# Gated cross-attention and quantised SwiGLU feed-forward block with index reordering

A Trainium2 kernel in Tile, and a series of changes to it. Each change is traced through the code, then its result is given.

The first stage walks 64 steps, eight per batch, and runs scores, probability transposes, weighted values and normalisation with lags of 0 to 3, while weight preparation and the next batch's projections are spread over the slots of the same steps. The reordered fp8-grid inputs of the feed-forward pass through the DRAM tiles `scr_x`, which `store` writes and `gather_x` reads by index. The second stage runs 16 row tiles in a software pipeline whose PE, DVE, ACT and Pool instructions are kept in program order by `InOrder`; the last batch's remaining steps sit in `behind_heads`, one per trip. Tile inserts the semaphores between writers and readers and hands out the slots of each tag. Grid values are stored multiplied by 120, so a product of two of them is brought back by `UNIT` = 1/14400.

## The inputs

The reference program's inputs, by name, type and shape:

~~~text
x: float32 [8, 256, 512]
ctx_2048: float32 [8, 256, 512]
mask_BxSxS2_ff0: float32 [8, 256, 256]
g_xattn: float32 [1]
g_ffn: float32 [1]
L0_xattn_wq: float32 [512, 512]
L0_xattn_bq: float32 [512]
L0_xattn_wk: float32 [512, 512]
L0_xattn_bk: float32 [512]
L0_xattn_wv: float32 [512, 512]
L0_xattn_bv: float32 [512]
L0_xattn_wo: float32 [512, 512]
L0_xattn_bo: float32 [512]
L0_ffn_w_gate: float32 [1408, 512]
L0_ffn_w_up: float32 [1408, 512]
L0_ffn_w_down: float32 [512, 1408]
L0_ffn_up_reorder_index: int32 [512]
L0_ffn_down_reorder_index: int32 [1408]
~~~

## The kernel

This version passes the check below.

~~~python
from contextlib import ExitStack
from functools import partial
import concourse.bass as bass
import concourse.tile as tile
from concourse import mybir
from concourse.masks import make_identity
from concourse._compat import with_exitstack
F32 = mybir.dt.float32
BF16 = mybir.dt.bfloat16
FP8 = mybir.dt.float8e4
I32 = mybir.dt.int32
U32 = mybir.dt.uint32
AF = mybir.ActivationFunctionType
ALU = mybir.AluOpType
AX = mybir.AxisListType
PSUM = bass.MemoryType.PSUM
DRAM = bass.MemoryType.DRAM
P = 128
MAGIC = 12582912.0
LN_EPS = 1e-5
Q_EPS = 1e-8
R127 = 1.0 / 127.0
R448 = 1.0 / 448.0
F8_MAX = 240.0
UNIT = 1.0 / (F8_MAX / 2) ** 2
class InOrder:
    def __init__(self, tc, engine):
        self.tc, self.engine = tc, engine
    def __getattr__(self, name):
        method = getattr(self.engine, name)
        def issue(*args, **kwargs):
            return self.tc.keep_in_program_order(method(*args, **kwargs))
        return issue
@with_exitstack
def tile_flamingo_block(
    ctx: ExitStack,
    tc: tile.TileContext,
    x: bass.AP,
    cond: bass.AP,
    mask: bass.AP,
    g_xattn: bass.AP,
    g_ffn: bass.AP,
    wq: bass.AP,
    bq: bass.AP,
    wk: bass.AP,
    bk: bass.AP,
    wv: bass.AP,
    bv: bass.AP,
    wo: bass.AP,
    bo: bass.AP,
    w_gate: bass.AP,
    w_up: bass.AP,
    w_down: bass.AP,
    up_idx: bass.AP,
    down_idx: bass.AP,
    out: bass.AP,
):
    nc = tc.nc
    B, S, C = x.shape
    L = cond.shape[1]
    I = w_gate.shape[0]
    H = 16
    D = C // H
    KC = C // P
    IC = I // P
    TPB = S // P
    LC = L // P
    NT = B * TPB
    HPC = P // D
    NP = H // 2
    PPC = HPC // 2
    ISD = float(1.0 / (D ** 0.5))
    ICH = [(s, min(512, I - s)) for s in range(0, I, 512)]
    xf = x.rearrange("b s c -> (b s) c")
    of = out.rearrange("b s c -> (b s) c")
    const = ctx.enter_context(tc.tile_pool(name="const", bufs=1))
    dram = ctx.enter_context(tc.tile_pool(name="dram", bufs=1, space=DRAM))
    def ctile(shape, name, dt=F32):
        return const.tile(shape, dt, tag=name, name=name)
    x_sb = ctile([P, NT, C], "x_sb")
    def load_x(b):
        nc.sync.dma_start(
            x_sb[:, b * TPB : (b + 1) * TPB, :], x[b].rearrange("(t p) c -> p t c", p=P)
        )
    gate = ctile([P, 2], "gate")
    nc.scalar.dma_start(gate[:, 0:1], g_xattn.partition_broadcast(P))
    nc.scalar.dma_start(gate[:, 1:2], g_ffn.partition_broadcast(P))
    d_i = ctile([P, IC], "d_i", I32)
    nc.scalar.dma_start(d_i, down_idx.rearrange("(k p) -> p k", p=P))
    u_i = ctile([P, KC], "u_i", I32)
    nc.scalar.dma_start(u_i, up_idx.rearrange("(k p) -> p k", p=P))
    bq_c = ctile([P, KC], "bq_c")
    nc.scalar.dma_start(bq_c, bq.rearrange("(k p) -> p k", p=P))
    bk_c = ctile([P, KC], "bk_c")
    nc.scalar.dma_start(bk_c, bk.rearrange("(k p) -> p k", p=P))
    bv_b = ctile([P, C], "bv_b")
    nc.scalar.dma_start(bv_b, bv.partition_broadcast(P))
    bo_b = ctile([P, C], "bo_b")
    nc.scalar.dma_start(bo_b, bo.partition_broadcast(P))
    ident = ctile([P, P], "ident")
    make_identity(nc, ident)
    ident_b = ctile([P, P], "ident_b", BF16)
    nc.vector.tensor_copy(ident_b, ident)
    zeros = ctile([P, IC], "zeros", BF16)
    nc.vector.memset(zeros, 0.0)
    one_b = ctile([P, 1], "one_b", BF16)
    nc.vector.memset(one_b, 1.0)
    dd_i = ctile([P, IC], "dd_i", I32)
    for k in range(IC):
        nc.gpsimd.indirect_dma_start(
            out=dd_i[:, k : k + 1],
            out_offset=None,
            in_=down_idx.rearrange("(r e) -> r e", e=1),
            in_offset=bass.IndirectOffsetOnAxis(ap=d_i[:, k : k + 1].bitcast(U32), axis=0),
        )
    wT = {n: ctile([P, KC, I], f"{n}T", BF16) for n in ("gate", "up")}
    wdT = ctile([P, IC, C], "wdT", BF16)
    s_w = {n: ctile([P, IC], f"s_{n}") for n in ("gate", "up")}
    s_d = ctile([P, KC], "s_d")
    mu_b = ctile([P, C], "mu_b")
    md_b = ctile([P, I], "md_b", BF16)
    mx2 = ctile([P, NT], "mx2")
    var2 = ctile([P, NT], "var2")
    scr_w = {
        n: dram.tile([C, I], BF16, tag=f"scr_{n}", name=f"scr_{n}") for n in ("gate", "up")
    }
    scr_d = dram.tile([I, C], BF16, tag="scr_d", name="scr_d")
    held_d = [dram.tile([I, 1], BF16, tag=f"held{k}", name=f"held{k}") for k in range(IC)]
    scr_x = [dram.tile([C, S], BF16, tag=f"scr_x{b}", name=f"scr_x{b}") for b in range(B)]
    def fp8_grid(rp, src, rs, dst, n, name, v_bufs=3):
        v = rp.tile([P, n], F32, tag="r_v", name=f"v_{name}", bufs=v_bufs)
        nc.scalar.activation(v, src, AF.Identity, scale=rs)
        a = rp.tile([P, n], FP8, tag="r_a", name=f"a_{name}")
        nc.scalar.activation(a, v, AF.Abs, scale=0.5, saturate=False)
        q = rp.tile([P, n], FP8, tag="r_q", name=f"q_{name}")
        nc.vector.tensor_scalar(q, v, F8_MAX, -F8_MAX, ALU.min, ALU.max, saturate=False)
        nc.vector.scalar_tensor_tensor(dst, a, F8_MAX / 2, q, ALU.max, ALU.mult)
    def scale_of(pool, mx, s, name):
        nc.vector.tensor_scalar(s, mx, R448, None, ALU.mult)
        rs = pool.tile([P, s.shape[-1]], F32, tag="rs", name=f"rs_{name}")
        nc.vector.reciprocal(rs, s)
        return rs
    def int8_scale(pool, mx, s, name):
        nc.vector.tensor_scalar(s, mx, R127, Q_EPS, ALU.mult, ALU.max)
        rs = pool.tile([P, s.shape[-1]], F32, tag="rs8", name=f"rs8_{name}")
        nc.vector.reciprocal(rs, s)
        return rs
    def absmax(dst, src):
        nc.vector.tensor_reduce(dst, src, AX.X, ALU.max, apply_absolute_value=True)
    wp = ctx.enter_context(tc.tile_pool(name="wp", bufs=1))
    rp = ctx.enter_context(tc.tile_pool(name="rp", bufs=2))
    tl = ctx.enter_context(tc.tile_pool(name="tl", bufs=2))
    sm = ctx.enter_context(tc.tile_pool(name="sm", bufs=4))
    ps_h = ctx.enter_context(tc.tile_pool(name="ps_h", bufs=2, space=PSUM))
    ps_m = ctx.enter_context(tc.tile_pool(name="ps_m", bufs=4, space=PSUM))
    scales = {}
    def two_banks(name):
        return ps_h.tile([P, 2, 512], F32, tag="h", name=name)
    def bank(name, dt=F32):
        n = 512 if dt == F32 else 1024
        return ps_m.tile([P, n], dt, tag="m", name=name)
    with ExitStack() as actx:
        ld = actx.enter_context(tc.tile_pool(name="ld", bufs=2))
        kv = actx.enter_context(tc.tile_pool(name="kv", bufs=2))
        at = actx.enter_context(tc.tile_pool(name="at", bufs=2))
        one = actx.enter_context(tc.tile_pool(name="one", bufs=1))
        mv1 = wp.tile([P, NT, 2], F32, tag="mv1", name="mv1")
        rstd1, nmean1, sx, rsx, qa, qb = (
            wp.tile([P, NT], F32, tag=n, name=n)
            for n in ("rstd1", "nmean1", "sx", "rsx", "qa", "qb")
        )
        def norm_stats(t):
            st = sm.tile([P, 6], F32, tag="st", name=f"st1_{t}")
            nc.vector.bn_stats(st, x_sb[:, t, :])
            nc.vector.bn_aggr(mv1[:, t, :], st)
        def norm_rstd(t0, t1):
            ts = slice(t0, t1)
            nc.vector.tensor_scalar(rstd1[:, ts], mv1[:, ts, 1], LN_EPS, None, ALU.add)
            nc.scalar.activation(rstd1[:, ts], rstd1[:, ts], AF.Sqrt)
            nc.vector.reciprocal(rstd1[:, ts], rstd1[:, ts])
            nc.vector.tensor_scalar(nmean1[:, ts], mv1[:, ts, 0], -1.0, None, ALU.mult)
        def norm_max(t):
            xc = rp.tile([P, C], F32, tag="r_v", name=f"xc_{t}", bufs=3)
            nc.scalar.activation(xc, x_sb[:, t, :], AF.Identity, bias=nmean1[:, t : t + 1])
            absmax(sx[:, t : t + 1], xc)
        def norm_scales(t0, t1):
            ts = slice(t0, t1)
            nc.vector.tensor_tensor(sx[:, ts], sx[:, ts], rstd1[:, ts], ALU.mult)
            nc.vector.tensor_scalar(sx[:, ts], sx[:, ts], R127, Q_EPS, ALU.mult, ALU.max)
            nc.vector.reciprocal(rsx[:, ts], sx[:, ts])
            nc.vector.tensor_tensor(qa[:, ts], rsx[:, ts], rstd1[:, ts], ALU.mult)
            nc.vector.tensor_tensor(qb[:, ts], qa[:, ts], nmean1[:, ts], ALU.mult)
        def norm_steps(t0, t1):
            steps = [partial(norm_stats, t) for t in range(t0, t1)]
            steps += [partial(norm_rstd, t0, t1)]
            steps += [partial(norm_max, t) for t in range(t0, t1)]
            return steps + [partial(norm_scales, t0, t1)]
        wT8 = {}
        s8 = {}
        for n, w in (("q", wq), ("o", wo)):
            wT8[n] = wp.tile([P, KC, C], BF16, tag=f"w{n}T", name=f"w{n}T")
            s8[n] = wp.tile([P, KC], F32, tag=f"s_{n}", name=f"s_{n}")
        wTf = {n: wp.tile([P, KC, C], F32, tag=f"w{n}T", name=f"w{n}T") for n in ("k", "v")}
        def load_halves(n, w, tag):
            halves = []
            for i in range(2):
                wr = tl.tile([P, 2, C], F32, tag=tag, name=f"wr_{n}{i}")
                nc.sync.dma_start(
                    wr, w[i * 2 * P : (i + 1) * 2 * P, :].rearrange("(k p) c -> p k c", p=P)
                )
                halves.append(wr)
            return [halves[k // 2][:, k % 2, :] for k in range(KC)]
        def prep_fp32(n, rows):
            for k in range(KC):
                wr = rows[k]
                pt = bank(f"pt_{n}{k}")
                for cc in range(KC):
                    nc.tensor.transpose(
                        pt[:, cc * P : (cc + 1) * P], wr[:, cc * P : (cc + 1) * P], ident
                    )
                nc.scalar.copy(
                    wTf[n][:, :, k * P : (k + 1) * P], pt.rearrange("p (c o) -> p c o", o=P)
                )
        def round_int8(src, rs, dst, name):
            w = rp.tile([P, C], F32, tag="r_v", name=f"ri_{name}", bufs=3)
            nc.vector.tensor_scalar(w, src, rs, MAGIC, ALU.mult, ALU.add)
            nc.vector.tensor_scalar(dst, w, -MAGIC, None, ALU.add)
        def transpose_bf16(src, dst, n, name):
            pt = bank(f"tb_{name}", BF16)
            for k in range(n):
                nc.tensor.transpose(
                    pt[:, k * P : (k + 1) * P], src[:, k * P : (k + 1) * P], ident_b
                )
            nc.any.tensor_copy(dst, pt[:, : n * P].rearrange("p (k o) -> p k o", o=P))
        def load_rows(n, w, tag, bufs):
            tiles = []
            for k in range(KC):
                wr = at.tile([P, C], F32, tag=tag, name=f"wr_{n}{k}", bufs=bufs)
                nc.sync.dma_start(wr, w[k * P : (k + 1) * P, :])
                tiles.append(wr)
            return tiles
        def prep_int8(n, tiles):
            for k, wr in enumerate(tiles):
                sk = s8[n][:, k : k + 1]
                absmax(sk, wr)
                rs = int8_scale(sm, sk, sk, f"w{n}{k}")
                qw = tl.tile([P, C], BF16, tag="q8", name=f"qw_{n}{k}", bufs=4)
                round_int8(wr, rs, qw, f"w{n}{k}")
                transpose_bf16(qw, wT8[n][:, :, k * P : (k + 1) * P], KC, f"w{n}{k}")
        def row_bcast(dst, cols, name):
            n = cols.shape[-1]
            for k0 in range(0, n, 4):
                m = min(4, n - k0)
                pb = bank(f"rb_{name}{k0}")
                for k in range(m):
                    nc.tensor.matmul(
                        pb[:, k * P : (k + 1) * P],
                        cols[:, k0 + k : k0 + k + 1].to_broadcast([P, P]),
                        ident,
                        start=True,
                        stop=True,
                    )
                nc.vector.tensor_copy(dst[:, k0 * P : (k0 + m) * P], pb[:, : m * P])
        def held_up():
            iota = tl.tile([P, C], F32, tag="xm", name="iota", bufs=1)
            nc.gpsimd.iota(
                iota, [[1, C]], base=0, channel_multiplier=0, allow_small_or_imprecise_dtypes=True
            )
            u_f = sm.tile([P, KC], F32, tag="u_f", name="u_f", bufs=1)
            nc.vector.tensor_copy(u_f, u_i)
            pc = bank("count_u")
            for k in range(KC):
                oh = tl.tile([P, C], BF16, tag="q8", name=f"oh_{k}", bufs=4)
                nc.vector.tensor_scalar(oh, iota, u_f[:, k : k + 1], None, ALU.is_equal)
                nc.tensor.matmul(
                    pc, one_b.to_broadcast([P, P]), oh, start=(k == 0), stop=(k == KC - 1)
                )
            nc.vector.tensor_scalar(mu_b, pc, 1.0, None, ALU.min)
        def mark_down(k):
            nc.gpsimd.indirect_dma_start(
                out=held_d[k][:, :],
                out_offset=bass.IndirectOffsetOnAxis(ap=d_i[:, k : k + 1].bitcast(U32), axis=0),
                in_=one_b,
                in_offset=None,
            )
        def held_down():
            rows = one.tile([P, I], BF16, tag="wd", name="held_rows")
            for k in range(IC):
                nc.sync.dma_start(rows[k : k + 1, :], held_d[k].rearrange("c e -> e c"))
            for s0, n in ICH:
                pc = bank(f"count_d{s0}")
                nc.tensor.matmul(
                    pc[:, :n],
                    one_b[:IC].to_broadcast([IC, P]),
                    rows[:IC, s0 : s0 + n],
                    start=True,
                    stop=True,
                )
                nc.vector.tensor_scalar(md_b[:, s0 : s0 + n], pc[:, :n], 1.0, None, ALU.min)
        def behind(steps):
            left = []
            def both(f):
                rest = f()
                while left:
                    left.pop()()
                if rest:
                    left.append(rest)
            return [partial(both, f) for f in steps] + [partial(both, lambda: None)]
        def prep_up(n, w, k):
            wr = ld.tile([P, C], F32, tag="wr", name=f"wr_{n}{k}", bufs=2)
            nc.gpsimd.indirect_dma_start(
                out=wr,
                out_offset=None,
                in_=w,
                in_offset=bass.IndirectOffsetOnAxis(ap=dd_i[:, k : k + 1].bitcast(U32), axis=0),
            )
            nc.gpsimd.tensor_tensor(wr, wr, mu_b, ALU.mult)
            mx = sm.tile([P, 1], F32, tag="mx", name=f"mx_{n}{k}")
            absmax(mx, wr)
            rs = scale_of(sm, mx, s_w[n][:, k : k + 1], f"{n}{k}")
            qw = tl.tile([P, C], BF16, tag="q8", name=f"q_{n}{k}", bufs=4)
            fp8_grid(rp, wr, rs, qw, C, f"{n}{k}")
            return partial(
                transpose_bf16, qw, wT[n][:, :, k * P : (k + 1) * P], KC, f"{n}{k}"
            )
        def gather_up(n):
            nc.sync.dma_start(scr_w[n].rearrange("(k p) i -> p k i", p=P), wT[n])
            for k in range(KC):
                nc.gpsimd.indirect_dma_start(
                    out=wT[n][:, k, :],
                    out_offset=None,
                    in_=scr_w[n][:, :],
                    in_offset=bass.IndirectOffsetOnAxis(ap=u_i[:, k : k + 1].bitcast(U32), axis=0),
                )
        def prep_down(k):
            wr = one.tile([P, I], F32, tag="wd", name=f"wd_{k}")
            nc.sync.dma_start(wr, w_down[k * P : (k + 1) * P, :])
            nc.vector.tensor_tensor(wr, wr, md_b, ALU.mult)
            mx = sm.tile([P, 1], F32, tag="mx", name=f"mx_d{k}")
            absmax(mx, wr)
            rs = scale_of(sm, mx, s_d[:, k : k + 1], f"d{k}")
            qws = []
            for s0, n in ICH:
                qws.append(tl.tile([P, 512], BF16, tag="q8", name=f"q_d{k}_{s0}", bufs=4))
                fp8_grid(rp, wr[:, s0 : s0 + n], rs, qws[-1][:, :n], n, f"d{k}_{s0}")
            def turned():
                for (s0, n), qw in zip(ICH, qws):
                    transpose_bf16(
                        qw,
                        wdT[:, s0 // P : (s0 + n) // P, k * P : (k + 1) * P],
                        n // P,
                        f"d{k}_{s0}",
                    )
            return turned
        def gather_down():
            nc.sync.dma_start(scr_d.rearrange("(k p) o -> p k o", p=P), wdT)
            for k in range(IC):
                nc.gpsimd.indirect_dma_start(
                    out=wdT[:, k, :],
                    out_offset=None,
                    in_=scr_d[:, :],
                    in_offset=bass.IndirectOffsetOnAxis(ap=d_i[:, k : k + 1].bitcast(U32), axis=0),
                )
        def load_batch(b):
            cr = ld.tile([P, LC, C], F32, tag="cr", name=f"cr_{b}", bufs=1)
            nc.sync.dma_start(cr, cond[b].rearrange("(t p) c -> p t c", p=P))
            mk = ld.tile([P, TPB, L], F32, tag="mk", name=f"mk_{b}")
            nc.sync.dma_start(mk, mask[b].rearrange("(t p) l -> p t l", p=P))
            return cr, mk
        def project_kv(b, cr):
            cT = ld.tile([P, KC, L], F32, tag="cT", name=f"cT_{b}", bufs=1)
            kT = kv.tile([P, KC, L], F32, tag="kT", name=f"kT_{b}")
            v = []
            def transposed(lt):
                pt = bank(f"ct_{b}_{lt}")
                for cc in range(KC):
                    nc.tensor.transpose(
                        pt[:, cc * P : (cc + 1) * P], cr[:, lt, cc * P : (cc + 1) * P], ident
                    )
                nc.scalar.copy(
                    cT[:, :, lt * P : (lt + 1) * P], pt.rearrange("p (c o) -> p c o", o=P)
                )
            def keys(oc):
                pk = bank(f"pk_{b}_{oc}")
                for cc in range(KC):
                    nc.tensor.matmul(
                        pk[:, :L],
                        wTf["k"][:, cc, oc * P : (oc + 1) * P],
                        cT[:, cc, :],
                        start=(cc == 0),
                        stop=(cc == KC - 1),
                    )
                nc.scalar.activation(
                    kT[:, oc, :], pk[:, :L], AF.Identity, bias=bk_c[:, oc : oc + 1]
                )
            def values(lt):
                if lt == 0:
                    v.append(kv.tile([P, LC, C], F32, tag="v", name=f"v_{b}"))
                pv = bank(f"pv_{b}_{lt}")
                for cc in range(KC):
                    nc.tensor.matmul(
                        pv,
                        cT[:, cc, lt * P : (lt + 1) * P],
                        wTf["v"][:, cc, :],
                        start=(cc == 0),
                        stop=(cc == KC - 1),
                    )
                nc.vector.tensor_tensor(v[0][:, lt, :], pv, bv_b, ALU.add)
            steps = [partial(transposed, lt) for lt in range(LC)]
            steps += [partial(keys, oc) for oc in range(KC)]
            steps += [partial(values, lt) for lt in range(LC)]
            return kT, v, steps
        def project_q(b):
            qT = kv.tile([P, KC, S], F32, tag="qT", name=f"qT_{b}")
            qxT = tl.tile([P, KC, S], BF16, tag="qxT", name=f"qxT_{b}")
            sxb = one.tile([P, S], F32, tag="sxb", name=f"sxb_{b}")
            qx = {}
            def rows():
                for nt in range(TPB):
                    t = b * TPB + nt
                    xc = rp.tile([P, C], F32, tag="r_v", name=f"xq_{t}", bufs=3)
                    nc.scalar.activation(
                        xc,
                        x_sb[:, t, :],
                        AF.Identity,
                        bias=qb[:, t : t + 1],
                        scale=qa[:, t : t + 1],
                    )
                    qx[nt] = tl.tile([P, C], BF16, tag="q8", name=f"qx_{t}", bufs=4)
                    nc.vector.tensor_scalar(qx[nt], xc, MAGIC, -MAGIC, ALU.add, ALU.add)
            def turned():
                pt = bank(f"qt_{b}", BF16)
                for nt in range(TPB):
                    for cc in range(KC):
                        nc.tensor.transpose(
                            pt[:, cc * S + nt * P : cc * S + (nt + 1) * P],
                            qx[nt][:, cc * P : (cc + 1) * P],
                            ident_b,
                        )
                nc.any.tensor_copy(qxT, pt.rearrange("p (c n) -> p c n", n=S))
                row_bcast(sxb, sx[:, b * TPB : (b + 1) * TPB], f"sx{b}")
            def queries(oc):
                pq = bank(f"pq_{b}_{oc}")
                for cc in range(KC):
                    nc.tensor.matmul(
                        pq[:, :S],
                        wT8["q"][:, cc, oc * P : (oc + 1) * P],
                        qxT[:, cc, :],
                        start=(cc == 0),
                        stop=(cc == KC - 1),
                    )
                nc.vector.scalar_tensor_tensor(
                    qT[:, oc, :], pq[:, :S], s8["q"][:, oc : oc + 1], sxb, ALU.mult, ALU.mult
                )
                nc.gpsimd.tensor_scalar(
                    qT[:, oc, :], qT[:, oc, :], bq_c[:, oc : oc + 1], ISD, ALU.add, ALU.mult
                )
            return qT, [rows, turned] + [partial(queries, oc) for oc in range(KC)]
        def attention(b, qT, kT, v, mk):
            o = tl.tile([P, TPB, C], F32, tag="o", name=f"o_{b}")
            sums = sm.tile([P, TPB, H], F32, tag="sums", name=f"sums_{b}", bufs=2)
            rsum = sm.tile([P, TPB, H], F32, tag="rsum", name=f"rsum_{b}", bufs=2)
            probs, probsT, poT = {}, {}, {}
            def in_turn(products):
                products[0]()
                with tc.high_priority():
                    for product in products[1:]:
                        tc.keep_in_program_order(product())
            def scores(i):
                if i % PPC:
                    return
                oc = i // PPC
                heads = range(oc * HPC, (oc + 1) * HPC)
                halves = [two_banks(f"s_{b}_{oc}_{j}") for j in range(PPC)]
                pss = {
                    h: halves[j // 2][:, j % 2, :].rearrange("p (n l) -> p n l", l=L)
                    for j, h in enumerate(heads)
                }
                def product(nt, h):
                    r0 = (h % HPC) * D
                    return nc.tensor.matmul(
                        pss[h][:, nt, :],
                        qT[r0 : r0 + D, oc, nt * P : (nt + 1) * P],
                        kT[r0 : r0 + D, oc, :],
                        start=True,
                        stop=True,
                    )
                in_turn([partial(product, nt, h) for nt in range(TPB) for h in heads])
                for h in heads:
                    sn = at.tile([P, TPB, L], F32, tag="sn", name=f"sn_{b}_{h}")
                    pr = at.tile([P, TPB, L], F32, tag="pr", name=f"pr_{b}_{h}", bufs=6)
                    nm = sm.tile([P, TPB], F32, tag="nm", name=f"nm_{b}_{h}")
                    for nt in range(TPB):
                        nc.vector.tensor_tensor_reduce(
                            out=sn[:, nt, :],
                            in0=pss[h][:, nt, :],
                            in1=mk[:, nt, :],
                            scale=-1.0,
                            scalar=3.0e38,
                            op0=ALU.add,
                            op1=ALU.min,
                            accum_out=nm[:, nt : nt + 1],
                        )
                        nc.scalar.activation(
                            pr[:, nt, :],
                            sn[:, nt, :],
                            AF.Exp,
                            bias=nm[:, nt : nt + 1],
                            scale=-1.0,
                            accum_out=sums[:, nt, h : h + 1],
                        )
                    probs[h] = pr
            def transposed(i):
                for h in (2 * i, 2 * i + 1):
                    pr = probs.pop(h)
                    pst = bank(f"t_{b}_{h}").rearrange("p (c n) -> p c n", n=S)
                    for nt in range(TPB):
                        for lc in range(LC):
                            nc.tensor.transpose(
                                pst[:, lc, nt * P : (nt + 1) * P],
                                pr[:, nt, lc * P : (lc + 1) * P],
                                ident,
                            )
                    pT = at.tile([P, LC, S], F32, tag="pT", name=f"pT_{b}_{h}", bufs=6)
                    if b == B - 1 and h % 2 == 0:
                        nc.vector.tensor_copy(pT, pst)
                    else:
                        nc.scalar.copy(pT, pst)
                    probsT[h] = pT
            def weighted(oc):
                heads = range((oc + 1) * HPC - 1, oc * HPC - 1, -1)
                poT[oc] = bank(f"poT_{b}_{oc}")[:, :S]
                def product(lc, h):
                    r0 = (h % HPC) * D
                    return nc.tensor.matmul(
                        poT[oc][r0 : r0 + D, :],
                        v[0][:, lc, h * D : (h + 1) * D],
                        probsT[h][:, lc, :],
                        start=(lc == 0),
                        stop=(lc == LC - 1),
                    )
                in_turn([partial(product, lc, h) for lc in range(LC) for h in heads])
                for h in heads:
                    del probsT[h]
                oT = tl.tile([P, S], F32, tag="oT", name=f"oT_{b}_{oc}", bufs=1)
                nc.scalar.copy(oT, poT[oc])
                poT[oc] = oT
            def normalised(oc):
                oT = poT.pop(oc)
                po = bank(f"po_{b}_{oc}")
                for nt in range(TPB):
                    nc.tensor.transpose(
                        po[:, nt * P : (nt + 1) * P], oT[:, nt * P : (nt + 1) * P], ident
                    )
                hs = slice(oc * HPC, (oc + 1) * HPC)
                nc.vector.reciprocal(rsum[:, :, hs], sums[:, :, hs])
                for nt in range(TPB):
                    nc.vector.tensor_tensor(
                        o[:, nt, oc * P : (oc + 1) * P].rearrange("p (h d) -> p h d", d=D),
                        po[:, nt * P : (nt + 1) * P].rearrange("p (h d) -> p h d", d=D),
                        rsum[:, nt, hs].unsqueeze(2).to_broadcast([P, HPC, D]),
                        ALU.mult,
                    )
            def products(i):
                if i % PPC == PPC - 1:
                    weighted(i // PPC)
            def finished(i):
                if i % PPC == PPC - 1:
                    normalised(i // PPC)
            return o, (scores, transposed, products, finished)
        def project_out(b, o):
            so = sm.tile([P, TPB], F32, tag="so", name=f"so_{b}")
            qoT = tl.tile([P, KC, S], BF16, tag="qxT", name=f"qoT_{b}")
            qo = {}
            def rows():
                mx = sm.tile([P, TPB], F32, tag="mxo", name=f"mxo_{b}")
                absmax(mx, o)
                rs = int8_scale(sm, mx, so, f"o{b}")
                for nt in range(TPB):
                    qo[nt] = tl.tile([P, C], BF16, tag="q8", name=f"qo_{b}_{nt}", bufs=4)
                    round_int8(o[:, nt, :], rs[:, nt : nt + 1], qo[nt], f"o{b}_{nt}")
            def turned():
                pt = bank(f"ot_{b}", BF16)
                for nt in range(TPB):
                    for cc in range(KC):
                        nc.tensor.transpose(
                            pt[:, cc * S + nt * P : cc * S + (nt + 1) * P],
                            qo[nt][:, cc * P : (cc + 1) * P],
                            ident_b,
                        )
                nc.any.tensor_copy(qoT, pt.rearrange("p (c n) -> p c n", n=S))
            def product(nt):
                t = b * TPB + nt
                py = bank(f"py_{t}")
                for cc in range(KC):
                    nc.tensor.matmul(
                        py,
                        qoT[:, cc, nt * P : (nt + 1) * P],
                        wT8["o"][:, cc, :],
                        start=(cc == 0),
                        stop=(cc == KC - 1),
                    )
                y = rp.tile([P, C], F32, tag="r_v", name=f"y_{t}", bufs=3)
                nc.vector.scalar_tensor_tensor(
                    y, py, so[:, nt : nt + 1], so_b, ALU.mult, ALU.mult
                )
                nc.gpsimd.tensor_tensor(x_sb[:, t, :], x_sb[:, t, :], bo_b, ALU.add)
                nc.gpsimd.tensor_tensor(x_sb[:, t, :], x_sb[:, t, :], y, ALU.add)
            return [rows, turned] + [partial(product, nt) for nt in range(TPB)]
        def quantise_x2(b):
            xT = tl.tile([P, KC, S], BF16, tag="x2T", name=f"x2T_{b}", bufs=1)
            def rows(nt):
                t = b * TPB + nt
                st = sm.tile([P, 6], F32, tag="st", name=f"st2_{t}")
                nc.vector.bn_stats(st, x_sb[:, t, :])
                mv = sm.tile([P, 2], F32, tag="mv", name=f"mv2_{t}")
                nc.vector.bn_aggr(mv, st)
                nc.vector.tensor_copy(var2[:, t : t + 1], mv[:, 1:2])
                xm = tl.tile([P, C], F32, tag="xm", name=f"xm_{t}", bufs=1)
                nc.vector.scalar_tensor_tensor(
                    xm, x_sb[:, t, :], mv[:, 0:1], mu_b, ALU.subtract, ALU.mult
                )
                mx = sm.tile([P, 1], F32, tag="mx", name=f"mx2_{t}")
                absmax(mx, xm)
                rs = scale_of(sm, mx, mx2[:, t : t + 1], f"x2_{t}")
                q2 = tl.tile([P, C], BF16, tag="q8", name=f"q2_{t}", bufs=4)
                fp8_grid(rp, xm, rs, q2, C, f"x2_{t}")
                return partial(
                    transpose_bf16, q2, xT[:, :, nt * P : (nt + 1) * P], KC, f"x2_{t}"
                )
            def store():
                nc.sync.dma_start(scr_x[b].rearrange("(k p) n -> p k n", p=P), xT)
            return behind([partial(rows, nt) for nt in range(TPB)]) + [store]
        cr, mk = load_batch(0)
        rows_k = load_halves("k", wk, "o")
        load_x(0)
        rows_v = load_rows("v", wv, "pT", 6)
        rows_q = load_rows("q", wq, "pr", 6)
        two = one.tile([P, 2, C], F32, tag="wd", name="wr_o01")
        nc.sync.dma_start(two, wo[: 2 * P, :].rearrange("(k p) c -> p k c", p=P))
        rows_o = [two[:, 0, :], two[:, 1, :]]
        for k in (2, 3):
            wr = ld.tile([P, C], F32, tag="wr", name=f"wr_o{k}", bufs=2)
            nc.sync.dma_start(wr, wo[k * P : (k + 1) * P, :])
            rows_o.append(wr)
        for b in range(1, B):
            load_x(b)
        tg = wp.tile([P, 2], F32, tag="tg", name="tg")
        nc.scalar.activation(tg, gate, AF.Tanh)
        nc.vector.tensor_copy(gate, tg)
        held_up()
        prep_fp32("k", rows_k)
        for f in norm_steps(0, TPB):
            f()
        kT, v, steps = project_kv(0, cr)
        for f in steps[: LC + KC]:
            f()
        prep_int8("q", rows_q)
        qT, q_steps = project_q(0)
        for f in q_steps:
            f()
        prep_fp32("v", rows_v)
        for f in steps[LC + KC :]:
            f()
        prep_int8("o", rows_o)
        def out_scales():
            row_bcast(so_b, s8["o"], "so")
            nc.vector.tensor_scalar(so_b, so_b, gate[:, 0:1], None, ALU.mult)
            nc.vector.tensor_scalar(bo_b, bo_b, gate[:, 0:1], None, ALU.mult)
        so_b = wp.tile([P, C], F32, tag="so_b", name="so_b")
        for table in held_d:
            nc.sync.dma_start(table.rearrange("(p k) e -> p (k e)", p=P), zeros)
        def gate_piece(k):
            mark_down(k)
            return prep_up("gate", w_gate, k)
        pieces = behind([partial(gate_piece, k) for k in range(IC)])
        pieces += behind(
            [partial(gather_up, "gate")] + [partial(prep_up, "up", w_up, k) for k in range(IC)]
        )
        pieces += behind(
            [partial(gather_up, "up"), held_down] + [partial(prep_down, k) for k in range(KC)]
        )
        pieces += [gather_down]
        def spread(slots, steps, first, end):
            for k, f in enumerate(steps):
                slots[first + k * (end - first) // len(steps)].append(f)
        s_x = wp.tile([P, NT], F32, tag="s_x", name="s_x")
        def row_scales(t0, t1):
            ts = slice(t0, t1)
            nc.vector.tensor_scalar(s_x[:, ts], var2[:, ts], LN_EPS, None, ALU.add)
            nc.scalar.activation(s_x[:, ts], s_x[:, ts], AF.Sqrt)
            nc.vector.reciprocal(s_x[:, ts], s_x[:, ts])
            nc.vector.scalar_tensor_tensor(
                s_x[:, ts], mx2[:, ts], UNIT, s_x[:, ts], ALU.mult, ALU.mult
            )
        def ffn_scales():
            for n, tag in (("gate", "wkT"), ("up", "wvT")):
                scales[n] = wp.tile([P, I], F32, tag=tag, name=f"sb_{n}")
                row_bcast(scales[n], s_w[n], n)
        def down_scales():
            scales["down"] = sd_b = wp.tile([P, C], F32, tag="wqT", name="sd_b")
            row_bcast(sd_b, s_d, "sd")
            nc.vector.tensor_scalar(sd_b, sd_b, gate[:, 1:2], None, ALU.mult)
        parts = {}
        for g in range(B * NP + 2):
            b, i = divmod(g, NP)
            if g == B * NP:
                slots[:2] = [], [partial(row_scales, 0, NT - TPB)]
            elif i == 0:
                slots = [[] for _ in range(NP)]
                o, parts[b] = attention(b, qT, kT, v, mk)
                if b == 0:
                    spread(slots, norm_steps(TPB, NT), 0, 4)
                    spread(slots, [out_scales], 5, 6)
                if b + 1 < B:
                    cr, mk = load_batch(b + 1)
                    kT, v, kv_steps = project_kv(b + 1, cr)
                    qT, q_steps = project_q(b + 1)
                    spread(slots, kv_steps, 0, 6)
                    spread(slots, q_steps, 4 if b == 0 else 3, 7)
                if b > 0:
                    spread(slots, project_out(b - 1, o_last) + quantise_x2(b - 1), 3, NP)
                if b < B - 1:
                    n0, n1 = (len(pieces) * k // (B - 1) for k in (b, b + 1))
                    spread(slots, pieces[n0:n1], 4 if b == 0 else 0, NP)
                if b == B - 1:
                    spread(slots, [ffn_scales, down_scales], 1, 5)
                o_last = o
            for lag in range(4):
                if 0 <= g - lag < B * NP:
                    parts[(g - lag) // NP][lag]((g - lag) % NP)
            for f in slots[i]:
                f()
        behind_heads = [partial(parts[B - 1][3], NP - 1)]
        behind_heads += project_out(B - 1, o_last) + quantise_x2(B - 1)
        behind_heads += [partial(row_scales, NT - TPB, NT)]
    with ExitStack() as fctx:
        fx = fctx.enter_context(tc.tile_pool(name="fx", bufs=3))
        fw = fctx.enter_context(tc.tile_pool(name="fw", bufs=2))
        fs = fctx.enter_context(tc.tile_pool(name="fs", bufs=4))
        pe, dve, act, pool = (
            InOrder(tc, e) for e in (nc.tensor, nc.vector, nc.scalar, nc.gpsimd)
        )
        HI = I // 2
        QI = HI // 2
        xg, tiles = {}, [{} for _ in range(NT)]
        def two(a):
            return a.rearrange("p (j q) -> p j q", q=QI)
        def gather_x(t):
            b, nt = divmod(t, TPB)
            if b >= B:
                return
            if nt == 0:
                xg[b] = fx.tile([P, KC, S], BF16, tag="xg", name=f"xg_{b}")
            for k in range(nt * KC // TPB, (nt + 1) * KC // TPB):
                pool.indirect_dma_start(
                    out=xg[b][:, k, :],
                    out_offset=None,
                    in_=scr_x[b][:, :],
                    in_offset=bass.IndirectOffsetOnAxis(ap=u_i[:, k : k + 1].bitcast(U32), axis=0),
                )
        def product(t, n, half):
            b, nt = divmod(t, TPB)
            ph = two_banks(f"p_{n}_{t}_{half}")
            for j in range(2):
                c0 = half * HI + j * QI
                for k in range(KC):
                    pe.matmul(
                        ph[:, j, :QI],
                        xg[b][:, k, nt * P : (nt + 1) * P],
                        wT[n][:, k, c0 : c0 + QI],
                        start=(k == 0),
                        stop=(k == KC - 1),
                    )
            tiles[t][n, half] = ph
        def scaled(t, n, half):
            h = tiles[t]
            u = fw.tile([P, HI], F32, tag=f"s_{n}", name=f"s_{n}_{t}_{half}")
            dve.scalar_tensor_tensor(
                two(u),
                h.pop((n, half))[:, :, :QI],
                s_x[:, t : t + 1],
                two(scales[n][:, half * HI : (half + 1) * HI]),
                ALU.mult,
                ALU.mult,
            )
            h["s", n, half] = u
        def silu(t, half):
            h = tiles[t]
            h["sl", half] = fw.tile([P, HI], F32, tag="sl", name=f"sl_{t}_{half}")
            act.activation(h["sl", half], h["s", "gate", half], AF.Silu)
        def gated(t, half):
            h = tiles[t]
            if half == 0:
                h["tt"] = fw.tile([P, I], F32, tag="tt", name=f"tt_{t}")
            pool.tensor_tensor(
                h["tt"][:, half * HI : (half + 1) * HI],
                h["s", "up", half],
                h["sl", half],
                ALU.mult,
            )
        def largest(t):
            h = tiles[t]
            mx = fs.tile([P, 1], F32, tag="mx", name=f"mxt_{t}")
            dve.tensor_reduce(mx, h["tt"], AX.X, ALU.max, apply_absolute_value=True)
            st = fs.tile([P, 1], F32, tag="st", name=f"st_{t}")
            dve.tensor_scalar(st, mx, R448, None, ALU.mult)
            h["rs"] = fs.tile([P, 1], F32, tag="rs", name=f"rs_t_{t}")
            dve.reciprocal(h["rs"], st)
            h["sy"] = fs.tile([P, 1], F32, tag="sy", name=f"sy_{t}")
            dve.tensor_scalar(h["sy"], st, UNIT, None, ALU.mult)
        def grid_parts(t):
            h = tiles[t]
            h["v"] = fw.tile([P, I], F32, tag="v", name=f"v_t_{t}")
            act.activation(h["v"], h["tt"], AF.Identity, scale=h["rs"])
            h["a"] = fw.tile([P, I], FP8, tag="a", name=f"a_t_{t}")
            act.activation(h["a"], h["v"], AF.Abs, scale=0.5, saturate=False)
        def grid_whole(t):
            h = tiles[t]
            q = fw.tile([P, I], FP8, tag="q", name=f"q_t_{t}")
            dve.tensor_scalar(q, h["v"], F8_MAX, -F8_MAX, ALU.min, ALU.max, saturate=False)
            h["qt"] = fw.tile([P, I], BF16, tag="qt", name=f"qt_{t}")
            dve.scalar_tensor_tensor(h["qt"], h["a"], F8_MAX / 2, q, ALU.max, ALU.mult)
        def turned(t):
            h = tiles[t]
            h["qT"] = fw.tile([P, IC, P], BF16, tag="qT", name=f"qtT_{t}")
            for k0 in range(0, IC, 8):
                m = min(8, IC - k0)
                pt = bank(f"ptq_{t}_{k0}", BF16).rearrange("p (k o) -> p k o", o=P)
                for k in range(m):
                    pe.transpose(pt[:, k, :], h["qt"][:, (k0 + k) * P : (k0 + k + 1) * P], ident_b)
                act.copy(h["qT"][:, k0 : k0 + m, :], pt[:, :m, :])
        def down(t):
            h = tiles[t]
            h["py"] = bank(f"yp_{t}")
            for k in range(IC):
                pe.matmul(
                    h["py"], h["qT"][:, k, :], wdT[:, k, :], start=(k == 0), stop=(k == IC - 1)
                )
        def finished(t):
            h = tiles[t]
            yo = fw.tile([P, C], F32, tag="yo", name=f"yo_{t}")
            dve.scalar_tensor_tensor(
                yo, h["py"], h["sy"], scales["down"], ALU.mult, ALU.mult
            )
            pool.tensor_tensor(yo, yo, x_sb[:, t, :], ALU.add)
            nc.sync.dma_start(of[t * P : (t + 1) * P, :], yo)
            tiles[t] = None
        for t in range(TPB + 1):
            gather_x(t)
        product(0, "gate", 0)
        product(0, "up", 0)
        for t in range(NT + 2):
            a, b, c = t < NT, 0 <= t - 1 < NT, 0 <= t - 2 < NT
            d = a and t + 1 < NT
            steps = [
                (a, scaled, t, "gate", 0),
                (a, product, t, "gate", 1),
                (a, silu, t, 0),
                (a, scaled, t, "up", 0),
                (a, product, t, "up", 1),
                (a, gated, t, 0),
                (a, gather_x, t + TPB + 1),
                (b, largest, t - 1),
                (b, grid_parts, t - 1),
                (c, down, t - 2),
                (a, scaled, t, "gate", 1),
                (d, product, t + 1, "gate", 0),
                (a, silu, t, 1),
                (a, scaled, t, "up", 1),
                (d, product, t + 1, "up", 0),
                (a, gated, t, 1),
                (b, grid_whole, t - 1),
                (b, turned, t - 1),
                (c, finished, t - 2),
            ]
            for due, f, *args in steps:
                if due:
                    f(*args)
            if t < len(behind_heads):
                behind_heads[t]()
_INS = [
    "x",
    "ctx_2048",
    "mask_BxSxS2_ff0",
    "g_xattn",
    "g_ffn",
    "L0_xattn_wq",
    "L0_xattn_bq",
    "L0_xattn_wk",
    "L0_xattn_bk",
    "L0_xattn_wv",
    "L0_xattn_bv",
    "L0_xattn_wo",
    "L0_xattn_bo",
    "L0_ffn_w_gate",
    "L0_ffn_w_up",
    "L0_ffn_w_down",
    "L0_ffn_up_reorder_index",
    "L0_ffn_down_reorder_index",
]
_OUTS = [((8, 256, 512), "float32")]
def kernel(**inputs):
    import numpy as _np
    import concourse.bacc as _bacc
    import concourse.tile as _tile
    from concourse import mybir as _mybir
    from concourse.bass_utils import run_bass_kernel_spmd as _run
    nc = _bacc.Bacc("TRN2", target_bir_lowering=False, num_devices=1)
    arrays, args = {}, []
    for name in _INS:
        a = _np.ascontiguousarray(inputs[name])
        arrays[f"in_{name}_dram"] = a
        args.append(
            nc.dram_tensor(
                f"in_{name}_dram", a.shape, _mybir.dt.from_np(a.dtype), kind="ExternalInput"
            ).ap()
        )
    for i, (shape, dtype) in enumerate(_OUTS):
        dt = _mybir.dt.from_np(_np.dtype(dtype))
        args.append(nc.dram_tensor(f"out_{i}_dram", shape, dt, kind="ExternalOutput").ap())
    with _tile.TileContext(nc) as tc:
        tile_flamingo_block(tc, *args)
    r = _run(nc, [arrays], core_ids=[0])
    got = tuple(r.results[0][f"out_{i}_dram"] for i in range(len(_OUTS)))
    return got[0]
~~~

## The check

Each version is built for the chip and then run in the instruction-level simulator with its race detector on. The run must end, and the outputs must be finite and agree with the reference within bounds. A version can fail by a data race (a PSUM bank conflict among them), a semaphore race, a deadlock, NaN or inf, wrong values, a read of memory that it has not written, or a refusal by the build. The simulator fills memory that was never written with NaN and refuses most reads of bytes that still belong to an earlier tile. Tile gives a tile its slot at its first write; tiles of one tag take their slots in the order in which the code first writes them, while other ready work may be reordered; a deadlock over slots is found when the kernel is built.

## Change 1, to the kernel above

~~~diff
--- before.py
+++ after.py
@@ -503,7 +503,7 @@
                         )
                         nc.scalar.activation(
                             pr[:, nt, :],
-                            sn[:, nt, :],
+                            pr[:, nt, :],
                             AF.Exp,
                             bias=nm[:, nt : nt + 1],
                             scale=-1.0,
~~~

This change makes the Exp activation in `scores` take its input from `pr[:, nt, :]` instead of `sn[:, nt, :]`, while the `tensor_tensor_reduce` still writes `sn`. Two things are to be checked: whether every byte of `pr` that the activation reads has been written for that tile, and whether the masked, negated scores that match `nm` are what the activation reads.

`scores` is first called with `b` = 0 and `i` = 0, and its first head starts at `nt` = 0. The `tensor_tensor_reduce` writes `sn[:, nt, :]` and `nm[:, nt : nt + 1]`. The next instruction is the activation, which now names `pr[:, nt, :]` both as output and as input. No line between the declaration of `pr` and this activation writes the tile, so the activation is the tile's first write and also reads it. Tag `pr` has six slots, and only the four `wq` tiles of `load_rows` used them before. A slot therefore holds bytes that nobody wrote or rows of `wq` from an earlier tile; none were written for this `pr`.

The masked, negated scores lie in `sn`, which no line reads any more. `nm` is the minimum of those values, so it matches `sn` and not the activation's input. A chip would turn leftover bytes into wrong probabilities. In the simulator the first Exp of batch 0, head 0 reads unwritten memory of `pr`.

Verdict: it reads memory that it has not written, or goes out of bounds.

Result: the version read memory that it had not written, or went out of bounds.

~~~text
RuntimeError: Attempt to read data for sbuf tensor pr_0_0_576 (id: 115) accessed memory that's uninitialized
~~~

## Change 2, to the kernel above

~~~diff
--- before.py
+++ after.py
@@ -492,7 +492,7 @@
                     nm = sm.tile([P, TPB], F32, tag="nm", name=f"nm_{b}_{h}")
                     for nt in range(TPB):
                         nc.vector.tensor_tensor_reduce(
-                            out=sn[:, nt, :],
+                            out=pr[:, nt, :],
                             in0=pss[h][:, nt, :],
                             in1=mk[:, nt, :],
                             scale=-1.0,
@@ -503,7 +503,7 @@
                         )
                         nc.scalar.activation(
                             pr[:, nt, :],
-                            sn[:, nt, :],
+                            pr[:, nt, :],
                             AF.Exp,
                             bias=nm[:, nt : nt + 1],
                             scale=-1.0,
@@ -635,7 +635,7 @@
         rows_k = load_halves("k", wk, "o")
         load_x(0)
         rows_v = load_rows("v", wv, "pT", 6)
-        rows_q = load_rows("q", wq, "pr", 6)
+        rows_q = load_rows("q", wq, "pr", 8)
         two = one.tile([P, 2, C], F32, tag="wd", name="wr_o01")
         nc.sync.dma_start(two, wo[: 2 * P, :].rearrange("(k p) c -> p k c", p=P))
         rows_o = [two[:, 0, :], two[:, 1, :]]
~~~

This change makes the `tensor_tensor_reduce` write into `pr`, makes Exp run in place there, keeps the declaration of `sn`, and has `load_rows` ask for 8 buffers of tag `pr`. Two things are to be checked: whether the requests for tag `pr` in `load_rows` and `scores` describe one consistent set of slots, and whether the tile `sn` may be declared without any access.

`load_rows("q", wq, "pr", 8)` runs in the prologue and passes its last argument on as `bufs=bufs`, so tag `pr` of pool `at` is first requested with 8 slots. The main loop reaches `scores` at `g` = 0 with `lag` = 0. For head 0 it requests a tile from the same pool with `tag="pr"` and `bufs=6`. Tiles of one tag share one set of `bufs` slots. Their shapes may differ, since a slot is as large as the largest tile of the tag, but one set cannot have both 8 and 6 slots. The two requests contradict each other.

`sn` is declared one line earlier, and nothing writes or reads it. Tile gives a slot at the first write, so this tile never takes one, and `tag="sn"` is requested by this line alone with the pool's default count. The tile `sn` may be declared without any access.

The build stops at the `pr` request of the first head, where the second count meets the first.

Verdict: the build refuses it.

Result: the version was refused by the build.

~~~text
AssertionError: In a pool, same tags must have the same bufs, align_bytes and offset, but bufs 6 != 8 or align_bytes 32 != 32 or offset None != None for pr
  line 923, in kernel: tile_flamingo_block(tc, *args)
  line 731, in tile_flamingo_block: parts[(g - lag) // NP][lag]((g - lag) % NP)
  line 491, in scores: pr = at.tile([P, TPB, L], F32, tag="pr", name=f"pr_{b}_{h}", bufs=6)
~~~

## Change 3, to the kernel above

~~~diff
--- before.py
+++ after.py
@@ -487,12 +487,11 @@
                     )
                 in_turn([partial(product, nt, h) for nt in range(TPB) for h in heads])
                 for h in heads:
-                    sn = at.tile([P, TPB, L], F32, tag="sn", name=f"sn_{b}_{h}")
-                    pr = at.tile([P, TPB, L], F32, tag="pr", name=f"pr_{b}_{h}", bufs=6)
+                    pr = at.tile([P, TPB, L], F32, tag="pr", name=f"pr_{b}_{h}", bufs=8)
                     nm = sm.tile([P, TPB], F32, tag="nm", name=f"nm_{b}_{h}")
                     for nt in range(TPB):
                         nc.vector.tensor_tensor_reduce(
-                            out=sn[:, nt, :],
+                            out=pr[:, nt, :],
                             in0=pss[h][:, nt, :],
                             in1=mk[:, nt, :],
                             scale=-1.0,
@@ -503,7 +502,7 @@
                         )
                         nc.scalar.activation(
                             pr[:, nt, :],
-                            sn[:, nt, :],
+                            pr[:, nt, :],
                             AF.Exp,
                             bias=nm[:, nt : nt + 1],
                             scale=-1.0,
@@ -635,7 +634,7 @@
         rows_k = load_halves("k", wk, "o")
         load_x(0)
         rows_v = load_rows("v", wv, "pT", 6)
-        rows_q = load_rows("q", wq, "pr", 6)
+        rows_q = load_rows("q", wq, "pr", 8)
         two = one.tile([P, 2, C], F32, tag="wd", name="wr_o01")
         nc.sync.dma_start(two, wo[: 2 * P, :].rearrange("(k p) c -> p k c", p=P))
         rows_o = [two[:, 0, :], two[:, 1, :]]
~~~

This change removes `sn`, lets the `tensor_tensor_reduce` write `pr` and Exp overwrite it in place, and asks for 8 buffers of tag `pr` in both `scores` and `load_rows`. Two things are to be checked: whether each Exp reads the finished reduce output of its own `pr[:, nt, :]` before overwriting it, and whether the 8 slots of `pr` fit in SBUF and come free in order.

For each `nt` the reduce on VectorE writes `pr[:, nt, :]` and `nm[:, nt : nt + 1]`; the activation on ScalarE reads both and writes `pr[:, nt, :]`. Tile tracks a write followed by a read of the same columns and places the semaphore wait between the engines. Input and output of the Exp coincide element for element, so no result lands on an element still to be read. The other `nt` uses other columns. Each Exp sees its own finished scores.

`sn` had the pool's default of two slots and the same shape as `pr`, so two slots leave `at` and two enter: the byte total is unchanged. Both requests now name 8. The first four tiles are `wq` rows, last read in `prep_int8("q", rows_q)` before the loop. Every even `i` writes four `pr` tiles; only two earlier heads still await `transposed(i - 1)` then, which makes 2 + 4 = 6 live of 8. Those transposes need no later `pr` tile, so slots come free in order.

Verdict: it passes the check.

Result: the version passed the check.

## Change 4, to the kernel above

~~~diff
--- before.py
+++ after.py
@@ -126,7 +126,9 @@
     }
     scr_d = dram.tile([I, C], BF16, tag="scr_d", name="scr_d")
     held_d = [dram.tile([I, 1], BF16, tag=f"held{k}", name=f"held{k}") for k in range(IC)]
-    scr_x = [dram.tile([C, S], BF16, tag=f"scr_x{b}", name=f"scr_x{b}") for b in range(B)]
+    scr_x = [
+        dram.tile([C, 2, S], BF16, tag=f"scr_x{b}", name=f"scr_x{b}") for b in range(B // 2)
+    ]
     def fp8_grid(rp, src, rs, dst, n, name, v_bufs=3):
         v = rp.tile([P, n], F32, tag="r_v", name=f"v_{name}", bufs=v_bufs)
         nc.scalar.activation(v, src, AF.Identity, scale=rs)
@@ -629,7 +631,9 @@
                     transpose_bf16, q2, xT[:, :, nt * P : (nt + 1) * P], KC, f"x2_{t}"
                 )
             def store():
-                nc.sync.dma_start(scr_x[b].rearrange("(k p) n -> p k n", p=P), xT)
+                nc.sync.dma_start(
+                    scr_x[b // 2][:, b % 2, :].rearrange("(k p) n -> p k n", p=P), xT
+                )
             return behind([partial(rows, nt) for nt in range(TPB)]) + [store]
         cr, mk = load_batch(0)
         rows_k = load_halves("k", wk, "o")
@@ -700,7 +704,7 @@
         def down_scales():
             scales["down"] = sd_b = wp.tile([P, C], F32, tag="wqT", name="sd_b")
             row_bcast(sd_b, s_d, "sd")
-            nc.vector.tensor_scalar(sd_b, sd_b, gate[:, 1:2], None, ALU.mult)
+            nc.vector.tensor_scalar(sd_b, sd_b, gate[:, 1:2], UNIT, ALU.mult, ALU.mult)
         parts = {}
         for g in range(B * NP + 2):
             b, i = divmod(g, NP)
@@ -735,7 +739,7 @@
         behind_heads += project_out(B - 1, o_last) + quantise_x2(B - 1)
         behind_heads += [partial(row_scales, NT - TPB, NT)]
     with ExitStack() as fctx:
-        fx = fctx.enter_context(tc.tile_pool(name="fx", bufs=3))
+        fx = fctx.enter_context(tc.tile_pool(name="fx", bufs=2))
         fw = fctx.enter_context(tc.tile_pool(name="fw", bufs=2))
         fs = fctx.enter_context(tc.tile_pool(name="fs", bufs=4))
         pe, dve, act, pool = (
@@ -746,17 +750,14 @@
         xg, tiles = {}, [{} for _ in range(NT)]
         def two(a):
             return a.rearrange("p (j q) -> p j q", q=QI)
-        def gather_x(t):
-            b, nt = divmod(t, TPB)
-            if b >= B:
-                return
-            if nt == 0:
-                xg[b] = fx.tile([P, KC, S], BF16, tag="xg", name=f"xg_{b}")
-            for k in range(nt * KC // TPB, (nt + 1) * KC // TPB):
+        def gather_x(j, k0, k1):
+            if k0 == 0:
+                xg[j] = fx.tile([P, KC, 2, S], BF16, tag="xg", name=f"xg_{j}")
+            for k in range(k0, k1):
                 pool.indirect_dma_start(
-                    out=xg[b][:, k, :],
+                    out=xg[j][:, k, :, :].rearrange("p b n -> p (b n)"),
                     out_offset=None,
-                    in_=scr_x[b][:, :],
+                    in_=scr_x[j].rearrange("c b n -> c (b n)"),
                     in_offset=bass.IndirectOffsetOnAxis(ap=u_i[:, k : k + 1].bitcast(U32), axis=0),
                 )
         def product(t, n, half):
@@ -767,7 +768,7 @@
                 for k in range(KC):
                     pe.matmul(
                         ph[:, j, :QI],
-                        xg[b][:, k, nt * P : (nt + 1) * P],
+                        xg[b // 2][:, k, b % 2, nt * P : (nt + 1) * P],
                         wT[n][:, k, c0 : c0 + QI],
                         start=(k == 0),
                         stop=(k == KC - 1),
@@ -803,12 +804,10 @@
             h = tiles[t]
             mx = fs.tile([P, 1], F32, tag="mx", name=f"mxt_{t}")
             dve.tensor_reduce(mx, h["tt"], AX.X, ALU.max, apply_absolute_value=True)
-            st = fs.tile([P, 1], F32, tag="st", name=f"st_{t}")
-            dve.tensor_scalar(st, mx, R448, None, ALU.mult)
+            h["st"] = fs.tile([P, 1], F32, tag="st", name=f"st_{t}")
+            dve.tensor_scalar(h["st"], mx, R448, None, ALU.mult)
             h["rs"] = fs.tile([P, 1], F32, tag="rs", name=f"rs_t_{t}")
-            dve.reciprocal(h["rs"], st)
-            h["sy"] = fs.tile([P, 1], F32, tag="sy", name=f"sy_{t}")
-            dve.tensor_scalar(h["sy"], st, UNIT, None, ALU.mult)
+            dve.reciprocal(h["rs"], h["st"])
         def grid_parts(t):
             h = tiles[t]
             h["v"] = fw.tile([P, I], F32, tag="v", name=f"v_t_{t}")
@@ -840,14 +839,12 @@
         def finished(t):
             h = tiles[t]
             yo = fw.tile([P, C], F32, tag="yo", name=f"yo_{t}")
-            dve.scalar_tensor_tensor(
-                yo, h["py"], h["sy"], scales["down"], ALU.mult, ALU.mult
-            )
+            act.activation(yo, h["py"], AF.Identity, scale=h["st"])
+            pool.tensor_tensor(yo, yo, scales["down"], ALU.mult)
             pool.tensor_tensor(yo, yo, x_sb[:, t, :], ALU.add)
             nc.sync.dma_start(of[t * P : (t + 1) * P, :], yo)
             tiles[t] = None
-        for t in range(TPB + 1):
-            gather_x(t)
+        gather_x(0, 0, KC)
         product(0, "gate", 0)
         product(0, "up", 0)
         for t in range(NT + 2):
@@ -860,7 +857,7 @@
                 (a, scaled, t, "up", 0),
                 (a, product, t, "up", 1),
                 (a, gated, t, 0),
-                (a, gather_x, t + TPB + 1),
+                (0 < t % 4 < 3 and t // 4 + 1 < B // 2, gather_x, t // 4 + 1, t % 4 * 2 - 2, t % 4 * 2),
                 (b, largest, t - 1),
                 (b, grid_parts, t - 1),
                 (c, down, t - 2),
~~~

This change pairs batches in `scr_x` and `xg`, gathers per pair with two `fx` buffers, and splits the final scaling between `act` and `pool`, with `UNIT` moved into `down_scales`. Two things are to be checked: whether each `gather_x` comes after both stores of its pair and before the products that read it, and whether `UNIT` enters the `down` product's scaling exactly once.

`store` of batch `b` writes half `b % 2` of `scr_x[b // 2]`. Batches 0 to 6 are stored inside the attention loop; batch 7's store is entry 8 of `behind_heads`, emitted at the end of trip 8. The gather condition holds at trips 1, 2, 5, 6, 9 and 10, for pairs 1, 2 and 3, with `k` 0–1 and then 2–3. Pair 3 is gathered after batch 7's store and first read by `product(12, "gate", 0)` in trip 11; pairs 1 and 2 are first read in trips 3 and 7. Tile turns this order into waits. With two slots, pair 2 replaces pair 0, last read in trip 3, and pair 3 replaces pair 1, last read in trip 7.

`qt` and `wdT` each carry `F8_MAX / 2` = 120, so `h["py"]` carries 14400. `h["st"]` is `mx` times `R448` without `UNIT`. `scales["down"]` holds the weight scale, the gate and `UNIT` = 1/14400. `finished` multiplies by each of the two once, so `UNIT` enters once. The `act` and `pool` instructions of `finished` wait only for instructions issued before them, so no circle forms there.

Verdict: it passes the check.

Result: the version passed the check.

## Change 5, on top of change 4

~~~diff
--- before.py
+++ after.py
@@ -704,7 +704,7 @@
         def down_scales():
             scales["down"] = sd_b = wp.tile([P, C], F32, tag="wqT", name="sd_b")
             row_bcast(sd_b, s_d, "sd")
-            nc.vector.tensor_scalar(sd_b, sd_b, gate[:, 1:2], UNIT, ALU.mult, ALU.mult)
+            nc.vector.tensor_scalar(sd_b, sd_b, gate[:, 1:2], None, ALU.mult)
         parts = {}
         for g in range(B * NP + 2):
             b, i = divmod(g, NP)
~~~

This change drops the factor `UNIT` from the `tensor_scalar` in `down_scales`, so `sd_b` is multiplied by the gate alone. Two things are to be checked: whether `UNIT` still enters the path from `h["py"]` to `yo` exactly once, and whether `h["st"]` carries every remaining factor that the grid values of `qt` require.

`grid_whole` forms `qt` as `max(a, 120) * q`. For small `v` that is 120 times the fp8 value, and for large `v` it is 240 times the halved value, so every entry is 120 times its grid value. `fp8_grid` builds `wdT` in the same way. Each term of the sum in `down` therefore carries 120 × 120 = 14400. In `finished` the activation scales `h["py"]` by `h["st"]`, and `pool` multiplies by `scales["down"]`. `down_scales` now forms that tile from `s_d` and the gate with a second scalar of `None`. `UNIT`, which is 1/14400, stands on no line between `h["py"]` and `yo`; its remaining use in `row_scales` belongs to the gate and up products.

`h["st"]` is `mx` times `R448`, the row scale whose reciprocal is `h["rs"]`. It undoes the division by that scale and nothing else, so it does not contain the missing factor.

The feed-forward branch reaches the addition of `x_sb[:, t, :]` 14400 times too large, and output 0 is wrong.

Verdict: it gives wrong values.

Result: the version gave wrong values.

~~~text
output 0 (8, 256, 512): relative error 1.450e+03 (under 2e-2 is asked for); farthest at (2, 54, 239): 14526.654296875 for 0.0706060528755188
~~~

## Change 6, to the kernel above

~~~diff
--- before.py
+++ after.py
@@ -700,7 +700,7 @@
         def down_scales():
             scales["down"] = sd_b = wp.tile([P, C], F32, tag="wqT", name="sd_b")
             row_bcast(sd_b, s_d, "sd")
-            nc.vector.tensor_scalar(sd_b, sd_b, gate[:, 1:2], None, ALU.mult)
+            nc.vector.tensor_scalar(sd_b, sd_b, gate[:, 1:2], UNIT, ALU.mult, ALU.mult)
         parts = {}
         for g in range(B * NP + 2):
             b, i = divmod(g, NP)
~~~

This change adds a second multiplication, by `UNIT`, to the `tensor_scalar` in `down_scales` that multiplies `sd_b` by the gate. Two things are to be checked: whether `h["sy"]` and `scales["down"]` together apply `UNIT` exactly once to `h["py"]`, and whether the two-operand `tensor_scalar` may mix the per-partition `gate[:, 1:2]` with an immediate in place.

`qt` and `wdT` each hold grid values times `F8_MAX / 2` = 120, so `h["py"]` is 14400 times the product wanted. `largest` computes `h["sy"]` from `st` with `UNIT` = 1/14400, which already cancels that factor. `finished` multiplies `h["py"]` by `h["sy"]` and by `scales["down"]` in one `scalar_tensor_tensor`. After the diff `scales["down"]` also contains `UNIT`. The two operands apply it twice, and the branch arrives as 1/14400 of its value.

The instruction itself is legal. `gate[:, 1:2]` is a per-partition fp32 operand and `UNIT` an immediate, the two kinds of scalar that the Trainium skill's VectorE page describes; `round_int8` already mixes `rs` with `MAGIC` in the same way. Output and input are the same `sd_b`, as on this line before the diff, so each element is replaced by its own result.

What decides is the arithmetic. The addition of `x_sb[:, t, :]` receives a feed-forward term 14400 times too small, and the output is little more than the residual.

Verdict: it gives wrong values.

Result: the version gave wrong values.

~~~text
output 0 (8, 256, 512): relative error 1.007e-01 (under 2e-2 is asked for); farthest at (2, 54, 239): -0.9381870031356812 for 0.0706060528755188
~~~

## Change 7, to the kernel above

~~~diff
--- before.py
+++ after.py
@@ -700,7 +700,7 @@
         def down_scales():
             scales["down"] = sd_b = wp.tile([P, C], F32, tag="wqT", name="sd_b")
             row_bcast(sd_b, s_d, "sd")
-            nc.vector.tensor_scalar(sd_b, sd_b, gate[:, 1:2], None, ALU.mult)
+            nc.vector.tensor_scalar(sd_b, sd_b, gate[:, 1:2], UNIT, ALU.mult, ALU.mult)
         parts = {}
         for g in range(B * NP + 2):
             b, i = divmod(g, NP)
@@ -803,12 +803,10 @@
             h = tiles[t]
             mx = fs.tile([P, 1], F32, tag="mx", name=f"mxt_{t}")
             dve.tensor_reduce(mx, h["tt"], AX.X, ALU.max, apply_absolute_value=True)
-            st = fs.tile([P, 1], F32, tag="st", name=f"st_{t}")
-            dve.tensor_scalar(st, mx, R448, None, ALU.mult)
+            h["st"] = fs.tile([P, 1], F32, tag="st", name=f"st_{t}")
+            dve.tensor_scalar(h["st"], mx, R448, None, ALU.mult)
             h["rs"] = fs.tile([P, 1], F32, tag="rs", name=f"rs_t_{t}")
-            dve.reciprocal(h["rs"], st)
-            h["sy"] = fs.tile([P, 1], F32, tag="sy", name=f"sy_{t}")
-            dve.tensor_scalar(h["sy"], st, UNIT, None, ALU.mult)
+            dve.reciprocal(h["rs"], h["st"])
         def grid_parts(t):
             h = tiles[t]
             h["v"] = fw.tile([P, I], F32, tag="v", name=f"v_t_{t}")
@@ -840,9 +838,8 @@
         def finished(t):
             h = tiles[t]
             yo = fw.tile([P, C], F32, tag="yo", name=f"yo_{t}")
-            dve.scalar_tensor_tensor(
-                yo, h["py"], h["sy"], scales["down"], ALU.mult, ALU.mult
-            )
+            act.activation(yo, h["py"], AF.Identity, scale=h["st"])
+            pool.tensor_tensor(yo, yo, scales["down"], ALU.mult)
             pool.tensor_tensor(yo, yo, x_sb[:, t, :], ALU.add)
             nc.sync.dma_start(of[t * P : (t + 1) * P, :], yo)
             tiles[t] = None
~~~

This change moves `UNIT` from `h["sy"]` into `down_scales`, keeps `h["st"]` per tile, and replaces the final `dve` operation in `finished` by an `act` scaling and a `pool` multiplication. Two things are to be checked: whether the `act` and `pool` program orders leave no circular wait over `h["py"]` and `yo`, and whether `UNIT` is applied exactly once to `h["py"]`.

In trip `t`, PE runs `down` for `t - 2` before ACT reaches the activation in `finished`. That `down` needs `h["qT"]`, which ACT copied in trip `t - 1`, earlier in its own order. ACT's new write of `yo` takes one of two slots; the tile two trips back is freed by Pool's operations and the output DMA of trip `t - 2`. Pool's two operations on `yo` wait for ACT in the same trip, and everything ACT does before that needs from Pool only work issued earlier, such as `gated` and `gather_x`. All waits point backwards, so there is no circle. Only ACT reads the PSUM tile `h["py"]`; Pool touches SBUF alone. `h["st"]` lives from trip `t + 1` to `t + 2`, at most two tiles of four slots.

`qt` and `wdT` each carry 120, so `h["py"]` carries 14400. `h["st"]` is `mx` times `R448` without `UNIT`, and `h["sy"]` is gone. `sd_b` is multiplied by the gate and by `UNIT` = 1/14400. `finished` uses each tile once, so the factor cancels exactly once.

Verdict: it passes the check.

Result: the version passed the check.

## Change 8, on top of change 3

~~~diff
--- before.py
+++ after.py
@@ -490,16 +490,17 @@
                     pr = at.tile([P, TPB, L], F32, tag="pr", name=f"pr_{b}_{h}", bufs=8)
                     nm = sm.tile([P, TPB], F32, tag="nm", name=f"nm_{b}_{h}")
                     for nt in range(TPB):
-                        nc.vector.tensor_tensor_reduce(
-                            out=pr[:, nt, :],
-                            in0=pss[h][:, nt, :],
-                            in1=mk[:, nt, :],
-                            scale=-1.0,
-                            scalar=3.0e38,
-                            op0=ALU.add,
-                            op1=ALU.min,
-                            accum_out=nm[:, nt : nt + 1],
-                        )
+                        with tc.high_priority():
+                            nc.vector.tensor_tensor_reduce(
+                                out=pr[:, nt, :],
+                                in0=pss[h][:, nt, :],
+                                in1=mk[:, nt, :],
+                                scale=-1.0,
+                                scalar=3.0e38,
+                                op0=ALU.add,
+                                op1=ALU.min,
+                                accum_out=nm[:, nt : nt + 1],
+                            )
                         nc.scalar.activation(
                             pr[:, nt, :],
                             pr[:, nt, :],
~~~

This change wraps the `tensor_tensor_reduce` in `scores`, which makes the first write to `pr`, in `tc.high_priority()`. Two things are to be checked: whether the slots of `pr` and `nm` that a raised reduce needs are released by work that does not wait behind it, and whether each Exp still follows the reduce that fills its `pr[:, nt, :]` and `nm`.

Each even `i` writes four `pr` tiles into eight slots, so a group of four heads takes the slots of the group two before it; the first takers after the four `wq` tiles follow the same count. The older group was last read by `transposed`, called for both its head pairs before this `scores`. Those transposes need the older Exps and a PSUM bank, none of which uses the new reduce's output. `nm` has four slots, one per head of a group, freed by the Exps of the preceding group on ScalarE, which need that group's reduces and no later one. Priority orders work that is ready; a reduce gets its slot after the release, and tiles of the tag are still first written in code order. No release lies behind the raised reduce.

Each Exp reads `pr[:, nt, :]` and `nm[:, nt : nt + 1]`, both written by the reduce just above it. Raising the reduce does not remove these dependencies, and Tile puts a wait on them. The other `nt` touches other columns.

Verdict: it passes the check.

Result: the version passed the check.

## Change 9, on top of change 4

~~~diff
--- before.py
+++ after.py
@@ -739,7 +739,7 @@
         behind_heads += project_out(B - 1, o_last) + quantise_x2(B - 1)
         behind_heads += [partial(row_scales, NT - TPB, NT)]
     with ExitStack() as fctx:
-        fx = fctx.enter_context(tc.tile_pool(name="fx", bufs=2))
+        fx = fctx.enter_context(tc.tile_pool(name="fx", bufs=3))
         fw = fctx.enter_context(tc.tile_pool(name="fw", bufs=2))
         fs = fctx.enter_context(tc.tile_pool(name="fs", bufs=4))
         pe, dve, act, pool = (
~~~

This change raises the buffer count of the pool `fx`, whose `xg` tiles now hold a pair of batches each, from 2 to 3. Two things are to be checked: whether three paired `xg` tiles fit in SBUF beside the pools open at the same time, and whether each `gather_x` still follows the stores into its `scr_x` pair.

An `xg` slot is `KC` × 2 × `S` × 2 = 4096 bytes per partition, so three take 12 KiB. `ld`, `kv`, `at` and `one` close with `actx` before `fx` opens. With `L` = 256 they hold 69 KiB plus 4·`I` bytes; `fx`, `fw` and `fs` hold under 17 KiB plus 40·`I`. The pools open throughout hold about 96.5 KiB plus 26·`I`. The untouched attention stage thus needs 165.5 KiB plus 30·`I`, which lies inside the 208 KiB of the Trainium skill's SBUF page for `I` up to 1408, in steps of 128. At 1408 the closed pools return 74.5 KiB and the new ones take under 72 KiB. Three tiles fit.

Pair 3 is gathered at trips 9 and 10. Its last store, batch 7, is entry 8 of `behind_heads`, emitted at the end of trip 8. Batches 0 to 6 are stored in the attention loop, before any gather. Tile tracks the `scr_x` tile, so each gather waits for both stores of its pair; a third slot removes none of these dependencies.

Verdict: it passes the check.

Result: the version passed the check.
